# A change to a kernel

A Trainium2 kernel in raw Bass. Each change is traced through the code before it is run; then its result is given, and at the end why.

## The inputs

The reference program's inputs, by name, type and shape:

~~~text
x: float32 [8, 256, 128]
cond_8: float32 [8, 8]
L0_cond_weight: float32 [8, 128, 128]
L0_cond_mask: float32 [128, 128]
L0_cond_bias: float32 [128]
L0_ffn_gate_w: float32 [128, 8]
L0_ffn_Wg: float32 [8, 128, 352]
L0_ffn_Wu: float32 [8, 128, 352]
L0_ffn_Wd: float32 [8, 352, 128]
L0_ffn_Sg: float32 [128, 176]
L0_ffn_Su: float32 [128, 176]
L0_ffn_Sd: float32 [176, 128]
L1_cond_skill_gate: float32 [8, 128, 512]
L1_cond_skill_up: float32 [8, 128, 512]
L1_cond_skill_down: float32 [8, 512, 128]
L1_cond_shared_gate: float32 [128, 512]
L1_cond_shared_up: float32 [128, 512]
L1_cond_shared_down: float32 [512, 128]
L1_ffn_in_proj_w: float32 [384, 128]
L1_ffn_in_proj_b: float32 [384]
L1_ffn_out_proj_w: float32 [128, 128]
L1_ffn_out_proj_b: float32 [128]
L1_ffn_ln1_g: float32 [128]
L1_ffn_ln1_b: float32 [128]
L1_ffn_ln2_g: float32 [128]
L1_ffn_ln2_b: float32 [128]
L1_ffn_wg: float32 [128, 8]
L1_ffn_w1: float32 [8, 128, 512]
L1_ffn_b1: float32 [8, 512]
L1_ffn_w2: float32 [8, 512, 128]
L1_ffn_b2: float32 [8, 128]
~~~

## The kernel

This version passes the check below. Parts that the changes do not touch are left out, as marked.

~~~python
from contextlib import ExitStack
import concourse.bass as bass
from concourse import mybir
import numpy as np
ALU = mybir.AluOpType
ACT = mybir.ActivationFunctionType
AX = mybir.AxisListType
F32 = mybir.dt.float32
F32R = mybir.dt.float32r
F16 = mybir.dt.float16
BF16 = mybir.dt.bfloat16
I32 = mybir.dt.int32
U32 = mybir.dt.uint32
P = 128
B, N, D = 8, 256, 128
T = B * N
NT = T // P
E = 8
# ... lines 19 to 21 left out
SG_COLS = 2 * FA + 64 + FB
# ... lines 23 to 25 left out
H, HD = 4, 32
G, GN = 16, 16
SUB, SN = 4, 4
SUBT = 32
# ... lines 30 to 33 left out
EPS = 1e-5
TO_TILE = 1.5 * 2.0 ** 30
SKILL_SCALE = 1.0 / 12.0
BLK = 4
NB = NT // BLK
# ... lines 39 to 67 left out
def block_kernel(nc, xT_d, x_d, cond_d, condk_d, cw_d, cmask_d, cbias_d, vecs_d, const_d, gate_d, wgu_d, wd_d,
                 sgu_d, sd_d, wexp_d, wsh_d, w1_d, w2_d, b1_d, b2_d, wqkv_d, wo_d, bqkv_d, wg_d, cols1_d, out_d):
    with ExitStack() as ctx:
        def sb(name, shape, dt=F32):
            return ctx.enter_context(nc.sbuf_tensor(name, shape, dt))
        def sem(name):
            return ctx.enter_context(nc.semaphore(name))
        bank = [ctx.enter_context(nc.psum_tensor(f"bank{i}", [P, 512], F32)) for i in range(8)]
# ... lines 76 to 80 left out
        y_bc = sb("y_bc", [P, B * E])
        cw = sb("cw", [P, 2, E, P])
        condk = sb("condk", [P, 16 + SUBT])
        cbias = sb("cbias", [P, 1])
        vecs = sb("vecs", [P, 4, P])
        cbias_bc, bo_bc, g2_bc, n2_bc = (vecs[:, i, :] for i in range(4))
        const = sb("const", [P, CONST_W])
        gate_w = sb("gate_w", [P, E])
        sgu = sb("sgu", [P, SG_COLS])
        sd = sb("sd", [P, 2, D])
        wk = [sb(f"wk{k}", [P, 3 * F1]) for k in range(2)]
        wsh = sb("wsh", [P, 3 * F1])
# ... lines 93 to 98 left out
        wg = sb("wg", [P, E])
# ... lines 100 to 105 left out
        lg = sb("lg", [P, NT, E])
# ... lines 107 to 110 left out
        t8 = sb("t8", [P, NT, E])
# ... lines 112 to 137 left out
        cmask, kron = acts[:, 0], acts[:, 1]
# ... lines 139 to 152 left out
        cols1 = sb("cols1", [P, 2])
# ... lines 154 to 158 left out
        zS = h0r[:].rearrange("p t d -> p (t d)")
# ... lines 160 to 174 left out
        vv = xs
# ... lines 176 to 195 stand in the diff
        rowm = {n: sb(n + "_b", [P, P], BF16) for n in ("row_before", "row_same", "row_same_before")}
        tsum = sb("tsum", [P, E])
        tsum_b = sb("tsum_b", [P, G, E], BF16)
        exb = sb("exb", [P, G, E], BF16)
        gk = sb("gk", [P, G, E])
        sm1 = sb("sm1", [P, 6, G])
        gkT = sb("gkT", [P, P])
        base = xs
        macc = batches(acts[:, 0:2].rearrange("p a n -> p (a n)"))
        fin = batches(acts[:, 2:4].rearrange("p a n -> p (a n)"))
        nrm2 = batches(wk[0][:, 0:1024])
# ... lines 207 to 222 left out
        x1g = sb("x1g", [P, G, D])
        cblk = sb("cblk", [P, G, D])
        s_xT, s_cond, s_const, s_sh, s_exp0, s_fold, s_wsh, s_attw = (
# ... lines 226 to 232 stand in the diff
            sem(n) for n in ("cond_weights_in", "cond_mixer_ready", "cond_weights_masked", "cond_weights_product",
                             "cond_weights_by_vector", "cond_weights_by_scalar"))
        s_h0p, s_r0p, s_h0, s_h0r, s_h0st, s_lgp = (
            sem(n) for n in ("h0T_product", "h0_rows_turned", "h0T_ready",
                             "h0_rows_ready", "h0_rows_stored", "logits_product"))
        s_ssu, s_sde = sem("shared_up_copied"), sem("shared_down_copied")
        s_pool = sem("pool_chain")
        s_castb, s_taken, s_pre, s_dlt, s_edl, s_onehot, s_tab, s_slots = (
            sem(n) for n in ("constants_cast", "taken_ready", "prefix_product", "gap_ready",
                             "gap_exp", "onehots_ready", "slot_table_product", "slots_ready"))
        s_cd, s_ce, s_cr = sem("cond_gap_ready"), sem("cond_exp"), sem("cond_router_ready")
# ... lines 244 to 249 left out
        s_xg = [sem(f"xg_in{i}") for i in range(4)]
# ... lines 251 to 263 left out
        s_dhi = [sem(f"down_hi{k}") for k in range(3)]
        s_dlo = [sem(f"down_lo{k}") for k in range(2)]
        s_lo0, s_hhi, s_hlo = sem("first_lo"), sem("gemma_hid_hi"), sem("gemma_hid_lo")
        s_x1lo, s_b1w2 = sem("x1T_lo_ready"), sem("b1_w2_terms")
        s_gu1, s_gl, s_m1, s_dn, s_z = (
            sem(n) for n in ("gemma_gu", "gelu_ready", "gemma_hid", "gemma_down", "z_ready"))
        s_zs = sem("z_by_subgroup")
        s_kz0, s_bq, s_qkp, s_qk, s_kk, s_ka = (
            sem(n) for n in ("kz_zeroed", "bq_scaled", "qk_product", "q_ready", "keys_ready_vector", "keys_ready_scalar"))
        s_S, s_V, s_shift, s_vv, s_exp, s_rd, s_pn, s_pz, s_O = (
            sem(n) for n in ("scores_product", "v_product", "scores_shifted", "v_ready", "probs_exp",
# ... lines 275 to 291 stand in the diff
        shared_bank = [(0, 1, 2) if blk % 2 == 0 else (3, 6, 7) for blk in range(NB)]
        down_bank = lambda j: 0 if isinstance(j, int) and j == SLOT_TILES - 1 else 7
        block = ctx.enter_context(nc.Block())
        def store_out(engine, batches_of_groups, members, stored):
            for q in batches_of_groups:
                if q < NB - 1:
                    engine.wait_ge(s_fo, q + 1)
                for j in members:
                    g = BLK * q + j
                    if q == NB - 1:
                        engine.wait_ge(s_fov, j + 1)
# ... lines 303 to 323 stand in the diff
            sp.dma_start(b2[:], b2_d).then_inc(s_fold, 16)
            sp.dma_start(wsh[:], wsh_d).then_inc(s_wsh, 16)
            sp.dma_start(wqkv[:], wqkv_d).then_inc(s_attw, 16)
            sp.dma_start(wo[:], wo_d).then_inc(s_attw, 16)
# ... lines 328 to 333 stand in the diff
            sp.wait_ge(s_cr, 1)
# ... lines 335 to 364 left out
            with sp.Fori(0, B // 2 - 1) as bp:
                for u in range(2):
# ... lines 367 to 373 stand in the diff
            store_out(sp, range(0, NB - 2), range(BLK), s_fst)
# ... lines 375 to 378 left out
        def _(pool):
            nc.gpsimd.memset(hid[:], 0.0).then_inc(s_hpad, 1)
            pool.wait_ge(s_const, 16)
            nc.gpsimd.tensor_copy(before_b[:], K("before")).then_inc(s_castb, 1)
            nc.gpsimd.tensor_copy(ones_b[:], K("ones")).then_inc(s_castb, 1)
            nc.gpsimd.tensor_copy(ident_b[:], K("ident")).then_inc(s_castb, 1)
            nc.gpsimd.tensor_copy(mask_b[:], K("mask").unsqueeze(1).broadcast_to([P, H, P])).then_inc(s_castb, 1)
            for n in rowm:
                nc.gpsimd.tensor_copy(rowm[n][:], K(n)).then_inc(s_castb, 1)
# ... lines 388 to 394 stand in the diff
                nc.gpsimd.tensor_tensor(t, sdn[:, BLK * (blk % 2):BLK * (blk % 2) + BLK], t, ALU.add).then_inc(s_xs, 1)
            shared_rows = (slice(0, FA), slice(64, 64 + FB))
# ... lines 397 to 432 left out
            def split_lo(b, k, which, hi, lo, hi_ready, lo_ready):
                pool.wait_ge(hi_ready[k], b + 1)
                nc.gpsimd.tensor_tensor(lo[k][:], wk[k][:, which], hi[k][:].bitcast(F32), ALU.subtract).then_inc(lo_ready[k], 1)
# ... lines 436 to 439 left out
            for b in range(1, B):
                split_lo(b, 1, slice(0, 2 * F1), w_hi, w_lo, s_whi, s_wlo)
                for k in range(2):
                    split_lo(b, k, slice(2 * F1, 3 * F1), d_hi, d_lo, s_dhi, s_dlo)
                if b + 2 < B:
# ... lines 445 to 463 stand in the diff
                    link(nc.gpsimd.tensor_scalar(z, z, -0.5, 1.5, ALU.mult, ALU.add))
                    link(nc.gpsimd.tensor_tensor(w, w, z, ALU.mult))
            def rows(vec):
# ... lines 467 to 480 stand in the diff
                pool.wait_ge(s_part, E // 2 * (g + 1))
                t = part[:, g % 4 - 1:g % 4 + 1]
                link(nc.gpsimd.tensor_tensor(t[:, :, 0:2], t[:, :, 0:2], t[:, :, 2:4], ALU.add))
                nc.gpsimd.tensor_tensor(t[:, :, 0], t[:, :, 0], t[:, :, 1], ALU.add).then_inc(s_psum, 1)
                if g in (BLK + 1, 2 * BLK + 1, G - 1):
                    q = min(g // BLK - 1, NB - 2)
                    pool.wait_ge(s_seed2, q + 1)
                    scale_and_shift(q).then_inc(s_rs2, 1)
                if g % BLK == 3 and g > BLK:
                    q = g // BLK - 1
                    pool.wait_ge(s_nr2, BLK * (q + 1))
                    link(nc.gpsimd.tensor_tensor(nrg2[:, q % 2], nrm2[:, q % 2], rows(g2_bc), ALU.mult))
                    if q == 0:
                        pool.wait_ge(s_xb, 1)
                    if q >= 2:
                        pool.wait_ge(s_fst[q % 2], 16 * BLK * (q // 2))
# ... lines 497 to 505 stand in the diff
                                     bias=cbias[:]).then_inc(s_h0, 1)
# ... lines 507 to 514 left out
            act.wait_ge(s_small, 32)
# ... lines 516 to 654 left out
            act.wait_ge(s_dn, 6 * B)
# ... lines 656 to 662 stand in the diff
                act.wait_ge(s_qkp, blk + 1)
                nc.scalar.activation(qT[:, c], bank[2 * (blk % 2)][:], ACT.Identity,
                                     bias=bq_s[:], scale=HD ** -0.5).then_inc(s_qk, 1)
                act.wait_ge(s_kz0, G)
                for h in range(2):
                    a = HD * h
                    nc.scalar.activation(
                        kz[a:a + HD, BLK * blk:BLK * blk + BLK, :, h, :].rearrange("p g s k -> p (g s) k"),
                        bank[2 * (blk % 2) + 1][a:a + HD, :].rearrange("p (t k) -> p t k", k=HD),
                        ACT.Identity, bias=bqkv[a:a + HD, 1:2]).then_inc(s_ka, 1)
# ... lines 673 to 675 left out
            def exponent(blk):
                act.wait_ge(s_shift, blk + 1)
                t = pr[:, blk % 2].rearrange("p j k -> p (j k)")
                nc.scalar.activation(t, t, ACT.Exp).then_inc(s_exp, 1)
            def values_out(blk):
# ... lines 681 to 684 left out
                for s in range(SUB):
                    nc.scalar.activation(rows_of_s[:, :, s, :], bank[s][:, 0:P].rearrange("p (t n) -> p t n", n=SN), ACT.Identity,
# ... lines 687 to 700 stand in the diff
            exponent(0)
# ... lines 702 to 710 left out
            normalise1(0)
# ... lines 712 to 720 stand in the diff
            nc.scalar.activation(gkT[:], bank[3][:, 0:P], ACT.Copy).then_inc(s_gkT, 1)
            def normalise2(q):
                act.wait_ge(s_rs2, q + 1)
                if q >= 2:
# ... lines 725 to 731 stand in the diff
                                     bank[4 + blk][:].rearrange("p (g d) -> p g d", g=BLK), ACT.Copy).then_inc(s_base, 1)
            base_copy(0)
            act.wait_ge(s_gk, 1)
            for g in range(G):
                act.wait_ge(s_ym, g + 1)
                if g >= 4:
                    act.wait_ge(s_acc, g - 3)
                for e in range(E // 2):
                    nc.scalar.activation(part[:, g % 4, e], bank[2 * (g % 4) + 1][:, D * e:D * e + D], ACT.Copy,
                                         scale=gk[:, g, E // 2 + e:E // 2 + e + 1]).then_inc(s_part, 1)
# ... lines 742 to 751 left out
        def _(pe):
            ident = K("ident")
            mm = nc.tensor.matmul
# ... lines 755 to 759 left out
            def keep_warm(count, target, source):
                for _ in range(count):
                    mm(target[:], source[:, 0:P], source[:, 0:BLK * P], start=True, stop=True)
            mask_flat = mask_b[:].rearrange("p h k -> p (h k)")
            zeros = hid[:].rearrange("p a n -> p (a n)")
            def cond_weights():
                for i in range(2):
                    pe.wait_ge(s_cwm, i + 1)
                    for half in range(2):
                        for b in range(4):
                            for a in range(0, P, SUBT):
                                ins = mm(bank[6 + half][a:a + SUBT, P * b:P * b + P],
                                         kron[:, P * (2 * i + half) + SUBT * b:P * (2 * i + half) + SUBT * b + SUBT],
                                         cwm[:, i, 4 * a:4 * a + P], start=(i == 0 and b == 0), stop=(i == 1), skip_group_check=True)
                        if i == 1:
                            ins.then_inc(s_wp, 1)
            def h0_columns(blk):
                pe.wait_ge(s_wbv if blk < 2 else s_wba, blk % 2 + 1)
                for b in (2 * blk, 2 * blk + 1):
                    last = mm(bank[blk][:, N * (b % 2):N * (b % 2) + N], wbt[:, b, :], xT[:, N * b:N * b + N],
                              start=True, stop=True)
                last.then_inc(s_h0p, 1)
            def h0_of_tiles(blk):
                for i in range(BLK):
# ... lines 784 to 790 stand in the diff
            pe.wait_ge(s_xT, 16)
# ... lines 792 to 807 stand in the diff
                mm(bank[4][:, 128:256], before_b[:], taken[:].rearrange("p t e -> p (t e)"), start=True, stop=True)
                mm(bank[4][:, 256:384], ones_b[:], taken[:].rearrange("p t e -> p e t"),
# ... lines 810 to 819 left out
            def shared_down(blk):
# ... lines 821 to 826 left out
                for i in range(BLK):
                    mm(bank[5][:, P * i:P * i + P], sact[:, blk % 2, 0, P * i:P * i + P], sd[:, 0], start=True, stop=False)
                    last = mm(bank[5][:, P * i:P * i + P], sact[0:64 + FB, blk % 2, 1, P * i:P * i + P], sd[0:64 + FB, 1],
                              start=False, stop=True)
                last.then_inc(s_sdp, 1)
            def slot_table(k):
                pe.wait_ge(s_ohx, 1)
                pe.wait_ge(s_onehot, 2 * k + 3)
                for i in range(NT * k, NT * k + NT):
                    last = mm(bank[5][:, 0:SLOT_TILES], ohlo[:, :, i], ohhi[:, :, i], start=(i == 0), stop=(i == 2 * NT - 1),
# ... lines 837 to 849 stand in the diff
            slot_table(0)
            slot_table(1)
            pe.wait_ge(s_ssl, 5)
            keep_warm(1, bank[0], const)
            pe.wait_ge(s_slots, 1)
            shared_down(1)
            keep_warm(1, bank[0], const)
            shared_down(2)
            def turn_x(j, r4, ring, gathers):
                pe.wait_ge(s_xg[r4], gathers * 16)
# ... lines 860 to 938 left out
            def gemma_down(b, hh, first):
# ... lines 940 to 947 left out
                for c in range(2):
# ... lines 949 to 951 left out
                    mm(o, d_hi[k][:, a:a + P], hb_hi[:, hh % 2, n], start=(hh == 0 and c == 0), stop=False,
                       skip_group_check=True)
# ... lines 954 to 984 left out
            gemma_down(B - 1, 4, False)
# ... lines 986 to 992 stand in the diff
                    pe.wait_ge(s_qk, blk - 1)
# ... lines 994 to 996 left out
                for i in range(2):
                    last = mm(bank[2 * (blk % 2) + i][:], wqkv[:, D * i:D * i + D], zS[:, 512 * blk:512 * blk + 512],
# ... lines 999 to 1038 left out
            def project(q):
                if q < 2:
                    pe.wait_ge(s_vv, NB)
                if q >= 2:
                    pe.wait_ge(s_res, q - 1)
                for j in range(BLK):
                    mm(bank[4 + q % 2][:, P * j:P * j + P], group(zT, BLK * q + j), ident, start=(j == 0), stop=False,
                       skip_group_check=True)
                pe.wait_ge(s_ae, SUB * (q + 1))
                for j in range(BLK):
                    last = mm(bank[4 + q % 2][:, P * j:P * j + P], attT[:, q % 2, P * j:P * j + P], wo[:], start=False,
# ... lines 1050 to 1074 stand in the diff
            qkv(2)
# ... lines 1076 to 1080 left out
            project(0)
            values(1)
            project(1)
# ... lines 1084 to 1111 stand in the diff
            mm(bank[2][:, 0:P], rowm["row_same"][:], flat(exb), start=False, stop=False)
            mm(bank[2][:, 0:P], rowm["row_same_before"][:], flat(oh1b), start=False, stop=True).then_inc(s_loc, 1)
            keep_warm(3, bank[3], mask_flat)
            pe.wait_ge(s_gk, 1)
            pe.transpose(bank[3][:, 0:P], flat(gk), ident).then_inc(s_gkp, 1)
            pe.wait_ge(s_gkT, 1)
            pe.wait_ge(s_cblk, 1)
            for blk in range(NB):
                for j in range(BLK):
                    last = mm(bank[4 + blk][:, P * j:P * j + P], gkT[:], cblk[:, BLK * blk + j], start=False, stop=True,
                              skip_group_check=True)
# ... lines 1123 to 1133 left out
        def _(dve):
            v = nc.vector
            chain = [0]
            def link(ins):
                chain[0] += 1
                ins.then_inc(s_dve, 1)
                dve.wait_ge(s_dve, chain[0])
            def row(ap, n):
                return ap.unsqueeze(1).broadcast_to([P, n, ap.shape[-1]])
            def col(ap, n=E):
                return ap.unsqueeze(2).broadcast_to([P, ap.shape[-1], n])
            def first_max(vals, n, top, index, onehot, tmp, steps=K("iota")[:, 0:E]):
                link(v.tensor_reduce(top, vals, AX.X, ALU.max))
                link(v.tensor_tensor(tmp, vals, col(top), ALU.is_lt))
                link(v.scalar_tensor_tensor(out=tmp, in0=tmp, scalar=float(E), in1=row(steps, n),
                                            op0=ALU.mult, op1=ALU.add))
                link(v.tensor_reduce(index, tmp, AX.X, ALU.min))
                link(v.tensor_tensor(onehot, row(steps, n), col(index), ALU.is_equal))
# ... lines 1152 to 1184 stand in the diff
                            condk[:, 0:16].rearrange("p (c b) -> p c b", c=4).unsqueeze(3).broadcast_to([P, 4, 4, SUBT]),
                            condk[:, 16:].unsqueeze(1).unsqueeze(1).broadcast_to([P, 4, 4, SUBT]), ALU.mult).then_inc(s_kron, 1)
            raw = cw[:, 0].rearrange("p e d -> p (e d)").rearrange("p (a n) -> p a n", a=2)
            dve.wait_ge(s_cw, 32)
            for i in range(2):
                v.tensor_tensor(cwm[:, i], raw[:, i], cmask[:], ALU.mult).then_inc(s_cwm, 1)
            dve.wait_ge(s_wp, 1)
            for i in range(2):
                v.tensor_copy(wbt[:, 2 * i:2 * i + 2].rearrange("p b d -> p (b d)"), bank[6][:, N * i:N * i + N]).then_inc(s_wbv, 1)
            dve.wait_ge(s_small, 32)
            for blk in (1, 3):
                dve.wait_ge(s_h0p, blk + 1)
# ... lines 1197 to 1203 stand in the diff
            dve.wait_ge(s_lgp, NB + 1)
# ... lines 1205 to 1207 left out
            first_max(logit, NT, mtop[0][:], itop[0][:], oh[0][:], t8[:], steps)
            link(v.scalar_tensor_tensor(out=logit, in0=oh[0][:], scalar=-BIG, in1=logit, op0=ALU.mult, op1=ALU.add))
            first_max(logit, NT, mtop[1][:], itop[1][:], oh[1][:], t8[:], steps)
            v.tensor_tensor(taken[:], oh[0][:], oh[1][:], ALU.add).then_inc(s_taken, 1)
            v.tensor_tensor(dlt[:], mtop[1][:], mtop[0][:], ALU.subtract).then_inc(s_dlt, 1)
# ... lines 1213 to 1300 left out
            def b1_by_w2(e, c):
# ... lines 1302 to 1304 left out
                if c == 0:
                    ins = v.tensor_scalar(out, w2_rows, b1_col, None, ALU.mult)
                else:
# ... lines 1308 to 1314 stand in the diff
                xgT_copy(j + 1, (j + 1) % 2, j >= 1)
# ... lines 1316 to 1319 left out
            for j in range(4, 6):
# ... lines 1321 to 1326 stand in the diff
                    xgT_copy(j + 1, (u + 1) % 2, True)
# ... lines 1328 to 1336 left out
            def x1_row(b, par, stored):
# ... lines 1338 to 1345 left out
                for i in range(2):
                    t = b * 2 + i
                    dve.wait_ge(s_half, b * 2 + i + 1)
                    ins = v.scalar_tensor_tensor(out=x1t[:, par, i], in0=yg[:, par, i, 1], scalar=stored["p"](1, t),
# ... lines 1350 to 1378 left out
            def gemma_hid(b, hh, ring):
# ... lines 1380 to 1385 left out
                if k < 2:
                    w = cwt[:, k, b:b + 1] if isinstance(b, int) else cwt[:, k, bass.ds(b, 1)]
                    ins = v.scalar_tensor_tensor(out=hid_bank[hh % 2][:], in0=gl[:, hh % 2], scalar=w,
                                                 in1=bank[2 + hh % 2][:], op0=ALU.mult, op1=ALU.mult)
                else:
                    ins = v.tensor_tensor(hid_bank[hh % 2][:], gl[:, hh % 2], bank[2 + hh % 2][:], ALU.mult)
# ... lines 1392 to 1413 left out
            dve.sem_inc(s_x1, 1)
            x1_lo(0, 0)
            for k, raw in enumerate((*wk, wsh)):
                dve.wait_ge(s_dhi[k], 1)
                v.tensor_tensor(d_lo[k][:], raw[:, 2 * F1:], d_hi[k][:].bitcast(F32), ALU.subtract).then_inc(s_lo0, 1)
# ... lines 1419 to 1422 left out
                dve_row(bp * 2 + 1, 1, bp * 64 + 64, bp * 2 + 1)
# ... lines 1424 to 1430 stand in the diff
                dve.wait_ge(s_kz0, G)
# ... lines 1432 to 1438 left out
            def shift_scores(blk):
# ... lines 1440 to 1444 left out
                v.tensor_tensor(pr[:, blk % 2], scored, col(smax[:, blk % 2], HD), ALU.subtract).then_inc(s_shift, 1)
            def denominators(blk):
                dve.wait_ge(s_exp, blk + 1)
                link(v.tensor_reduce(den[:, blk % 2], pr[:, blk % 2], AX.X, ALU.add))
                v.reciprocal(rden[:, blk % 2], den[:, blk % 2]).then_inc(s_rd, 1)
            def turn_probs(blk):
                dve.wait_ge(s_pn, blk + 1)
                if blk >= 2:
                    dve.wait_ge(s_O, blk - 1)
# ... lines 1454 to 1474 stand in the diff
            keys_out(2)
# ... lines 1476 to 1486 left out
            residual(0)
# ... lines 1488 to 1501 stand in the diff
            by_e = oh1[:].rearrange("p g e -> p e g")
# ... lines 1503 to 1505 left out
            link(v.tensor_tensor(exb[:].rearrange("p g e -> p e g"), incl[:], tot[:], ALU.subtract))
            link(v.tensor_copy(tsum_b[:], row(incl[:, :, G - 1], G)))
            dve.sem_inc(s_oh1, 1)
# ... lines 1509 to 1518 left out
            for p in range(G // 2):
# ... lines 1520 to 1524 left out
                for e in range(E // 2):
                    for g in (2 * p, 2 * p + 1):
# ... lines 1527 to 1529 left out
                        ins = v.scalar_tensor_tensor(
# ... lines 1531 to 1533 left out
                        ins.then_inc(s_dve, 1)
                dve.wait_ge(s_psum, p + 1)
                for g in (2 * p, 2 * p + 1):
                    dve.wait_ge(s_dve, chain[0] - 1 + g % 2)
                    acc = macc[:, q % 2, g % BLK]
                    v.tensor_tensor(acc, acc, part[:, g % 4, 0], ALU.add).then_inc(s_acc, 1)
# ... lines 1540 to 1550 stand in the diff
                v.tensor_tensor(nrg2[:, q % 2, j], nrm2[:, q % 2, j], g2_bc, ALU.mult).then_inc(s_dve, 1)
                chain[0] += 1
            for j in range(BLK):
                dve.wait_ge(s_dve, chain[0] - BLK + 1 + j)
                v.tensor_tensor(fin[:, q % 2, j], nrg2[:, q % 2, j], x1g[:, BLK * q + j], ALU.add).then_inc(s_fov, 1)
def kernel(**a):
# ... lines 1557 to 1573 left out
    ins = {
# ... lines 1575 to 1614 left out
~~~

## The check

Each version is built for the chip and then run in the instruction-level simulator with its race detector on. The run must end, and the outputs must be finite and agree with the reference within bounds. A version can fail by a data race, a semaphore race, a deadlock, NaN or inf, wrong values, a read of memory that it has not written, or a refusal by the build. The simulator fills memory that was never written with NaN and refuses most reads of bytes that still belong to an earlier tile. The race detector takes semaphore waits and drains, with what follows from them, as order. Queue order serves between TensorE's matmuls and transposes, except in the row-tile case below; on another engine it does not order a compute instruction's write after an earlier compute instruction's read, whatever the distance. It also counts as data races, when nothing orders them, two engines on one PSUM bank and 32-partition quadrant, reads included; two matmuls from different row tiles of one tiling mode into one bank and quadrant; and two Pool instructions in which different Q7 cores both read or both write the same 16 partitions, the cores being counted from each operand's start partition. A wait on an engine's compute instruction covers its earlier compute instructions. Most reads of SBUF or PSUM bytes last written under another tensor's name are refused, padding included.

## Change 1, to the kernel above

~~~diff
--- before.py
+++ after.py
@@ -176,20 +176,23 @@
         def batches(buffer):
             return buffer.rearrange("p (a j d) -> p a j d", a=2, j=BLK)
         attT = wk[1][:, 0:1024].rearrange("p (a n) -> p a n", a=2)
-        res = batches(wsh[:, 0:1024])
+        def four_batches(buffer):
+            return buffer.rearrange("p (a j d) -> p a j d", a=NB, j=BLK)
+        res = four_batches(zS)
         prod_flat = prod[:].rearrange("p a e d -> p (a e d)")
-        nrm = batches(prod_flat[:, 0:1024])
+        nrm = four_batches(prod_flat)
         part = prod_flat.rearrange("p (a e d) -> p a e d", a=4, e=E // 2)
-        st1 = sb("st1", [P, 2, BLK, 6])
-        mv1 = sb("mv1", [P, 2, BLK, 2])
-        var_e = sb("var_e", [P, 2, BLK])
-        rs1 = sb("rs1", [P, 2, BLK])
-        newton = sb("newton", [P, 2, BLK])
-        half_var = sb("half_var", [P, 2, BLK])
+        st1 = sb("st1", [P, NB, BLK, 6])
+        mv1 = sb("mv1", [P, NB, BLK, 2])
+        var_e = sb("var_e", [P, NB, BLK])
+        rs1 = sb("rs1", [P, NB, BLK])
+        newton = sb("newton", [P, NB, BLK])
+        half_var = sb("half_var", [P, NB, BLK])
         warm = sb("warm", [P, 1])
-        shift1 = sb("shift1", [P, 2, BLK])
+        shift1 = sb("shift1", [P, NB, BLK])
         y1T = cw[:, :, :, :].rearrange("p a e d -> p (a e) d")
-        lg1 = lg
+        logits1 = bank[2][:, 0:G * E].rearrange("p (g e) -> p g e", g=G)
+        turn_bank = [bank[i] for i in (6, 7, 0, 1)]
         e1 = lgb
         oh1 = oh[0]
         oh1b = sb("oh1b", [P, G, E], BF16)
@@ -226,7 +229,7 @@
             sem(n) for n in ("xT_in", "cond_in", "const_in", "shared_in", "experts_in",
                              "fold_in", "gemma_shared_in", "attention_in"))
         s_dve = sem("dve_chain")
-        s_condk, s_small = sem("cond_values_in"), sem("small_in")
+        s_condk, s_small, s_sgu = sem("cond_values_in"), sem("small_in"), sem("shared_gate_up_in")
         s_h0v, s_sactv = sem("h0T_ready_vector"), sem("shared_act_vector")
         s_ohx = sem("tile_onehots_by_token")
         s_cw, s_kron, s_cwm, s_wp, s_wbv, s_wba = (
@@ -275,17 +278,17 @@
                              "rden_ready", "probs_scaled", "probs_turned", "o_product"))
         s_ae, s_Y, s_res, s_YT, s_yT = (
             sem(n) for n in ("attT_ready", "proj_product", "residual_ready", "y1_turned", "y1T_ready"))
-        s_seed, s_rs1, s_nr1, s_nr1v, s_xb, s_acc, s_seed2, s_rs2, s_nr2, s_fov = (
-            sem(n) for n in ("norm1_seed", "norm1_scale_ready", "norm1_scaled", "norm1_last_scaled",
+        s_seed, s_rs1, s_nr1, s_nr1v, s_yTv, s_xb, s_acc, s_seed2, s_rs2, s_nr2, s_fov = (
+            sem(n) for n in ("norm1_seed", "norm1_scale_ready", "norm1_scaled", "norm1_last_scaled", "y1T_last_ready",
                              "x1_plus_bias", "moe_accumulated", "norm2_seed", "norm2_scale_ready",
                              "norm2_scaled", "last_final_ready"))
         s_l1, s_gap1, s_e1, s_oh1, s_loc, s_gk, s_gkp, s_gkT, s_bp, s_base = (
             sem(n) for n in ("moe_logits", "moe_gap", "moe_exp", "moe_onehot", "moe_location",
                              "moe_gates", "gates_turned", "gatesT_ready", "bias_product",
                              "base_ready"))
-        s_x1g, s_cblk, s_ym, s_fo, s_lgc, s_part, s_psum = (
+        s_x1g, s_cblk, s_ym, s_fo, s_part, s_psum = (
             sem(n) for n in ("x1_grouped_in", "cblk_ready", "moe_product", "final_ready",
-                             "moe_logits_copied", "moe_parts_ready", "moe_parts_summed"))
+                             "moe_parts_ready", "moe_parts_summed"))
         s_fsta = sem("out_stored_by_scalar")
         s_fst = [sem(f"out_stored{i}") for i in range(2)]
         group = lambda ap, g: ap[:, P * g:P * g + P]
@@ -303,21 +306,25 @@
                     engine.dma_start(out_d[:, GN * g:GN * g + GN, :], fin[:, q % 2, j, :]).then_inc(stored[q % 2], 16)
         @block.sync
         def _(sp):
+            sp.dma_start(condk[:], condk_d).then_inc(s_condk, 16)
             sp.dma_start(cw[:, 0].rearrange("p e d -> p (e d)"), cw_d).then_inc(s_cw, 16)
-            sp.dma_start(cmask, cmask_d.unsqueeze(0).broadcast_to([P // SUBT, SUBT, 512])).then_inc(s_cw, 16)
+            for i in range(4):
+                sp.dma_start(cmask[SUBT * i:SUBT * i + SUBT], cmask_d).then_inc(s_cw, 16)
             sp.dma_start(xT[:], xT_d).then_inc(s_xT, 16)
+            sp.dma_start(cbias[:], cbias_d).then_inc(s_small, 16)
+            sp.dma_start(gate_w[:], gate_d).then_inc(s_small, 16)
             sp.dma_start(const[:], const_d).then_inc(s_const, 16)
-            sp.dma_start(y_bc[:], cond_d.rearrange("b e -> (b e)").partition_broadcast(P)).then_inc(s_cond, 16)
-            sp.dma_start(vecs[:], vecs_d.partition_broadcast(P)).then_inc(s_cond, 16)
-            sp.dma_start(sgu[:], sgu_d).then_inc(s_sh, 16)
+            sp.dma_start(sgu[:], sgu_d).then_inc(s_sgu, 16)
             sp.dma_start(sd[:], sd_d).then_inc(s_sh, 16)
             sp.dma_start(xs[:], x_d.rearrange("(t p) d -> p t d", p=P)).then_inc(s_sh, 16)
+            sp.dma_start(y_bc[:], cond_d.rearrange("b e -> (b e)").partition_broadcast(P)).then_inc(s_cond, 16)
             sp.dma_start(wgu[:], wgu_d).then_inc(s_exp0, 16)
             sp.dma_start(wd[:], wd_d).then_inc(s_exp0, 16)
             for blk in range(NB):
                 sp.wait_ge(s_h0r, blk + 1)
                 sp.dma_start(h0_rows[512 * blk:512 * blk + 512, :].rearrange("(t p) d -> p t d", p=P),
                              h0r[:, BLK * blk:BLK * blk + BLK, :]).then_inc(s_h0st, 16)
+            sp.wait_ge(s_xg[1], 16)
             sp.dma_start(w12in[:, 0], w1_d).then_inc(s_fold, 16)
             sp.dma_start(w12in[:, 1], w2_d).then_inc(s_fold, 16)
             sp.dma_start(b1[:], b1_d).then_inc(s_fold, 16)
@@ -328,6 +335,7 @@
             sp.dma_start(bqkv[:], bqkv_d).then_inc(s_attw, 16)
             sp.dma_start(wg[:], wg_d).then_inc(s_attw, 16)
             sp.dma_start(cols1[:], cols1_d).then_inc(s_attw, 16)
+            sp.dma_start(vecs[:], vecs_d.partition_broadcast(P)).then_inc(s_attw, 16)
             gate_up_part, down_part = slice(0, 2 * F1), slice(2 * F1, 3 * F1)
             def load_skill(e, k, part, loaded):
                 sp.dma_start(wk[k][:, part], wexp_d[bass.ds(e, 1), :, part].rearrange("a p n -> (a p) n")).then_inc(loaded, 16)
@@ -367,7 +375,7 @@
                     row_traffic(bp * 2 + u + 1, (u + 1) % 2)
             row_traffic(B - 1, 1)
             sp.wait_ge(s_x1st, 16 * B)
-            sp.wait_ge(s_dn, 6 * B)
+            sp.wait_ge(s_gu1, 6 * B - 2)
             for l in range(B):
                 sp.dma_start(x1g[GN * l:GN * l + GN, :, :],
                              x1_rows[N * l:N * l + N, :].rearrange("(g n) d -> n g d", n=GN)).then_inc(s_x1g, 16)
@@ -388,7 +396,7 @@
             for k in range(2):
                 nc.gpsimd.tensor_copy(step_h[k], K("iota")[:, 64 * k:64 * k + 64].unsqueeze(2).broadcast_to([P, 64, 2 * NT])).then_inc(s_castb, 1)
             nc.gpsimd.tensor_copy(token_h[:], K("token").unsqueeze(1).broadcast_to([P, 2, NT])).then_inc(s_castb, 1)
-            pool.wait_ge(s_sh, 48)
+            pool.wait_ge(s_sh, 32)
             def shared_xs(blk):
                 pool.wait_ge(s_sde, blk + 1)
                 t = xs[:, BLK * blk:BLK * blk + BLK]
@@ -445,19 +453,20 @@
                     gather_results(b + 2)
                 for g in range((b - 1) * G // (B - 1), b * G // (B - 1)):
                     nc.gpsimd.memset(kz[:, g], 0.0).then_inc(s_kz0, 1)
+            pool.wait_ge(s_x1g, 16 * B)
+            pool.wait_ge(s_attw, 96)
+            nc.gpsimd.tensor_tensor(x1g[:], x1g[:], n2_bc.unsqueeze(1).broadcast_to([P, G, D]), ALU.add).then_inc(s_xb, 1)
             pool.wait_ge(s_cge, 1)
-            pool.wait_ge(s_dn, 6 * B)
+            pool.wait_ge(s_gu1, 6 * B)
             nc.gpsimd.tensor_tensor(cblk[:], c_ge[:].unsqueeze(1).broadcast_to([P, G, D]),
                                     K("own_group").unsqueeze(2).broadcast_to([P, G, D]), ALU.mult).then_inc(s_cblk, 1)
-            pool.wait_ge(s_x1g, 16 * B)
-            nc.gpsimd.tensor_tensor(x1g[:], x1g[:], n2_bc.unsqueeze(1).broadcast_to([P, G, D]), ALU.add).then_inc(s_xb, 1)
             chain = [0]
             def link(ins):
                 chain[0] += 1
                 ins.then_inc(s_pool, 1)
                 pool.wait_ge(s_pool, chain[0])
             def newton_steps(q):
-                w, z, v = rs1[:, q % 2], newton[:, q % 2], var_e[:, q % 2]
+                w, z, v = rs1[:, q], newton[:, q], var_e[:, q]
                 for _ in range(3):
                     link(nc.gpsimd.tensor_tensor(z, w, w, ALU.mult))
                     link(nc.gpsimd.tensor_tensor(z, z, v, ALU.mult))
@@ -467,14 +476,14 @@
                 return vec.unsqueeze(1).broadcast_to([P, BLK, D])
             def scale_and_shift(q):
                 newton_steps(q)
-                link(nc.gpsimd.tensor_tensor(shift1[:, q % 2], mv1[:, q % 2, :, 0], rs1[:, q % 2], ALU.mult))
-                return nc.gpsimd.tensor_scalar(shift1[:, q % 2], shift1[:, q % 2], -1.0, None, ALU.mult)
+                link(nc.gpsimd.tensor_tensor(shift1[:, q], mv1[:, q, :, 0], rs1[:, q], ALU.mult))
+                return nc.gpsimd.tensor_scalar(shift1[:, q], shift1[:, q], -1.0, None, ALU.mult)
             for blk in range(NB):
                 pool.wait_ge(s_rd, blk + 1)
                 t = pr[:, blk % 2]
                 nc.gpsimd.tensor_tensor(t, t, rden[:, blk % 2].unsqueeze(2).broadcast_to([P, BLK * H, HD]),
                                         ALU.mult).then_inc(s_pn, 1)
-            for q in range(NB - 1):
+            for q in range(NB // 2):
                 pool.wait_ge(s_seed, q + 1)
                 scale_and_shift(q).then_inc(s_rs1, 1)
             for g in range(1, G, 2):
@@ -497,9 +506,6 @@
                     nc.gpsimd.tensor_tensor(fin[:, q % 2], nrg2[:, q % 2], x1g[:, BLK * q:BLK * q + BLK], ALU.add).then_inc(s_fo, 1)
         @block.scalar
         def _(act):
-            act.dma_start(condk[:], condk_d).then_inc(s_condk, 16)
-            act.dma_start(cbias[:], cbias_d).then_inc(s_small, 16)
-            act.dma_start(gate_w[:], gate_d).then_inc(s_small, 16)
             def h0T_out(blk):
                 act.wait_ge(s_h0p, blk + 1)
                 nc.scalar.activation(h0T[:, 512 * blk:512 * blk + 512], bank[blk][:], ACT.Identity,
@@ -656,7 +662,7 @@
             nc.scalar.activation(subgroup_columns(B - 1), bank[4][:, 0:N].rearrange("p (t n) -> p t n", n=SN),
                                  ACT.Copy).then_inc(s_zs, 1)
             z_copy(B - 1)
-            act.wait_ge(s_attw, 80)
+            act.wait_ge(s_attw, 96)
             act.wait_ge(s_bq, 1)
             def qkv_out(blk):
                 c = slice(512 * blk, 512 * blk + 512)
@@ -687,14 +693,12 @@
                                          bias=bqkv[:, 2:3]).then_inc(s_ae, 1)
             def normalise1(q):
                 act.wait_ge(s_rs1, q + 1)
-                if q >= 2:
-                    act.wait_ge(s_YT, q - 1)
                 for j in range(BLK):
-                    nc.scalar.activation(nrm[:, q % 2, j], res[:, q % 2, j], ACT.Identity,
-                                         bias=shift1[:, q % 2, j:j + 1], scale=rs1[:, q % 2, j:j + 1]).then_inc(s_nr1, 1)
+                    nc.scalar.activation(nrm[:, q, j], res[:, q, j], ACT.Identity,
+                                         bias=shift1[:, q, j:j + 1], scale=rs1[:, q, j:j + 1]).then_inc(s_nr1, 1)
             def y1T_out(q):
                 act.wait_ge(s_YT, q + 1)
-                nc.scalar.activation(y1T[:, BLK * q:BLK * q + BLK], bank[6 + q % 2][:].rearrange("p (g k) -> p g k", g=BLK),
+                nc.scalar.activation(y1T[:, BLK * q:BLK * q + BLK], turn_bank[q][:].rearrange("p (g k) -> p g k", g=BLK),
                                      ACT.Identity, bias=cols1[:, 1:2], scale=cols1[:, 0:1]).then_inc(s_yT, 1)
             qkv_out(0)
             qkv_out(1)
@@ -712,9 +716,7 @@
             y1T_out(0)
             normalise1(1)
             y1T_out(1)
-            normalise1(2)
             y1T_out(2)
-            y1T_out(3)
             act.wait_ge(s_gap1, 1)
             nc.scalar.activation(e1[:], t8[:], ACT.Exp).then_inc(s_e1, 1)
             act.wait_ge(s_gkp, 1)
@@ -725,7 +727,7 @@
                     act.wait_ge(s_fo, q - 1)
                 for j in range(BLK):
                     nc.scalar.activation(nrm2[:, q % 2, j], macc[:, q % 2, j], ACT.Identity,
-                                         bias=shift1[:, q % 2, j:j + 1], scale=rs1[:, q % 2, j:j + 1]).then_inc(s_nr2, 1)
+                                         bias=shift1[:, q, j:j + 1], scale=rs1[:, q, j:j + 1]).then_inc(s_nr2, 1)
             def base_copy(blk):
                 act.wait_ge(s_bp, blk + 1)
                 nc.scalar.activation(base[:, BLK * blk:BLK * blk + BLK],
@@ -784,7 +786,7 @@
                     last = pe.transpose(row_bank[blk][:, P * i:P * i + P], group(h0T, BLK * blk + i), ident)
                 last.then_inc(s_r0p, 1)
             pe.wait_ge(s_hpad, 1)
-            keep_warm(3, bank[5], zeros)
+            keep_warm(4, bank[5], zeros)
             pe.wait_ge(s_kron, 1)
             cond_weights()
             keep_warm(1, bank[5], zeros)
@@ -792,16 +794,20 @@
             h0_columns(0)
             h0_columns(1)
             pe.wait_ge(s_small, 32)
+            h0_columns(2)
             logits(0)
-            h0_columns(2)
+            h0_columns(3)
             logits(1)
-            h0_columns(3)
+            keep_warm(1, bank[5], zeros)
             logits(2)
             logits(3)
             pe.wait_ge(s_const, 16)
             mm(bank[4][:, 480:480 + E], ident, K("iota")[:, 0:E], start=True, stop=True).then_inc(s_lgp, 1)
-            for blk in range(NB):
-                h0_of_tiles(blk)
+            h0_of_tiles(0)
+            h0_of_tiles(1)
+            keep_warm(1, bank[5], zeros)
+            h0_of_tiles(2)
+            h0_of_tiles(3)
             def prefixes():
                 pe.wait_ge(s_castb, 4 + len(rowm))
                 pe.wait_ge(s_taken, 1)
@@ -837,13 +843,14 @@
                               skip_group_check=True)
                 if k == 1:
                     last.then_inc(s_tab, 1)
-            pe.wait_ge(s_sh, 48)
+            pe.wait_ge(s_sgu, 16)
             pe.wait_ge(s_h0r, 1)
             shared_gu(0)
             prefixes()
             pe.wait_ge(s_h0r, NB)
             shared_gu(1)
             shared_gu(2)
+            pe.wait_ge(s_sh, 32)
             shared_down(0)
             shared_gu(3)
             pe.wait_ge(s_sde, 1)
@@ -986,7 +993,7 @@
             keep_warm(5, bank[6], mask_flat)
             gemma_down(B - 1, 5, False)
             keep_warm(3, bank[6], mask_flat)
-            pe.wait_ge(s_attw, 80)
+            pe.wait_ge(s_attw, 96)
             pe.wait_ge(s_zs, B)
             def qkv(blk):
                 if blk >= 2:
@@ -1050,25 +1057,28 @@
                               stop=True, skip_group_check=True)
                 last.then_inc(s_Y, 1)
             def turn_y(q):
-                if q < NB - 1:
+                if q < 2:
                     pe.wait_ge(s_nr1, BLK * (q + 1))
+                    pe.wait_ge(s_shift, q + 3)
                 else:
-                    keep_warm(8, bank[2], mask_flat)
-                    pe.wait_ge(s_nr1v, 1)
-                if q < 2:
-                    pe.wait_ge(s_shift, q + 3)
-                if q >= 2:
-                    pe.wait_ge(s_lgc, q - 1)
+                    pe.wait_ge(s_nr1v, q - 1)
                 for j in range(BLK):
-                    last = pe.transpose(bank[6 + q % 2][:, P * j:P * j + P], nrm[:, q % 2, j], ident)
+                    last = pe.transpose(turn_bank[q][:, P * j:P * j + P], nrm[:, q, j], ident)
                 last.then_inc(s_YT, 1)
             def router(q):
-                if q == NB - 1:
-                    keep_warm(3, bank[2], mask_flat)
-                pe.wait_ge(s_yT, q + 1)
+                if q < NB - 1:
+                    pe.wait_ge(s_yT, q + 1)
+                else:
+                    pe.wait_ge(s_yTv, 1)
                 for g in range(BLK * q, BLK * q + BLK):
-                    last = mm(bank[6 + q % 2][:, E * (g % BLK):E * (g % BLK) + E], y1T[:, g], wg[:], start=True, stop=True)
+                    last = mm(logits1[:, g], y1T[:, g], wg[:], start=True, stop=True)
                 last.then_inc(s_l1, 1)
+            def base_rows(q):
+                if q < 2:
+                    pe.wait_ge(s_res, q + 3)
+                for j in range(BLK):
+                    mm(bank[4 + q][:, P * j:P * j + P], y1T[:, BLK * q + j], ident, start=(j == 0), stop=False,
+                       skip_group_check=True)
             qkv(0)
             qkv(1)
             scores(0)
@@ -1084,28 +1094,27 @@
             values(2)
             project(2)
             values(3)
+            project(3)
+            keep_warm(2, bank[3], mask_flat)
             turn_y(0)
-            project(3)
+            keep_warm(2, bank[3], mask_flat)
             router(0)
+            base_rows(0)
             turn_y(1)
+            keep_warm(2, bank[3], mask_flat)
             router(1)
             turn_y(2)
+            turn_y(3)
             router(2)
-            turn_y(3)
+            keep_warm(1, bank[3], mask_flat)
             router(3)
             def moe_product(g):
                 for i in range(2):
                     last = mm(bank[2 * (g % 4) + i][:], y1T[:, g], W12[:, 512 * i:512 * i + 512], start=True, stop=True)
                 last.then_inc(s_ym, 1)
             moe_product(0)
-            for g in range(G):
-                if g == 0:
-                    pe.wait_ge(s_res, NB)
-                    pe.wait_ge(s_lgc, NB - 1)
-                if g == G - BLK:
-                    pe.wait_ge(s_lgc, NB)
-                mm(bank[4 + g // BLK][:, P * (g % BLK):P * (g % BLK) + P], y1T[:, g], ident, start=(g % BLK == 0), stop=False,
-                   skip_group_check=True)
+            for q in range(1, NB):
+                base_rows(q)
             pe.wait_ge(s_oh1, 1)
             flat = lambda t: t[:].rearrange("p g e -> p (g e)")
             mm(bank[2][:, 0:P], rowm["row_before"][:], flat(tsum_b), start=True, stop=False)
@@ -1152,33 +1161,34 @@
             def row_stats(src, q):
                 for j in range(BLK):
                     chain[0] += 1
-                    v.bn_stats(st1[:, q % 2, j], src[:, q % 2, j]).then_inc(s_dve, 1)
+                    v.bn_stats(st1[:, q, j], src[:, j]).then_inc(s_dve, 1)
                 return chain[0]
             def row_moments(q, stats):
                 dve.wait_ge(s_dve, stats)
                 for j in range(BLK):
-                    ins = v.bn_aggr(mv1[:, q % 2, j], st1[:, q % 2, j])
-                link(ins)
+                    ins = v.bn_aggr(mv1[:, q, j], st1[:, q, j])
                 chain[0] += 1
-                v.tensor_scalar(var_e[:, q % 2], mv1[:, q % 2, :, 1], EPS, None, ALU.add).then_inc(s_dve, 1)
+                ins.then_inc(s_dve, 1)
                 return chain[0]
-            def first_guess(q, variances):
-                dve.wait_ge(s_dve, variances)
-                w = rs1[:, q % 2]
-                link(v.tensor_scalar(w.bitcast(I32), var_e[:, q % 2].bitcast(I32), 1, None, ALU.logical_shift_right))
+            def first_guess(qs, aggregated):
+                dve.wait_ge(s_dve, aggregated)
+                w = rs1[:, qs]
+                link(v.tensor_scalar(var_e[:, qs], mv1[:, qs, :, 1], EPS, None, ALU.add))
+                link(v.tensor_scalar(w.bitcast(I32), var_e[:, qs].bitcast(I32), 1, None, ALU.logical_shift_right))
                 return v.tensor_scalar(w.bitcast(I32), w.bitcast(I32), -1.0, float(0x5f3759df), ALU.mult, ALU.add)
             def moments(src, q):
-                return first_guess(q, row_moments(q, row_stats(src, q)))
-            def last_normalise(src, out, q):
-                w, z, h = rs1[:, q % 2], newton[:, q % 2], half_var[:, q % 2]
-                link(v.tensor_scalar(h, var_e[:, q % 2], -0.5, None, ALU.mult))
+                return first_guess(slice(q, q + 1), row_moments(q, row_stats(src, q)))
+            def scales(qs):
+                w, z, h = rs1[:, qs], newton[:, qs], half_var[:, qs]
+                link(v.tensor_scalar(h, var_e[:, qs], -0.5, None, ALU.mult))
                 for _ in range(3):
                     link(v.tensor_tensor(z, w, w, ALU.mult))
                     link(v.tensor_tensor(z, z, h, ALU.mult))
                     link(v.scalar_tensor_tensor(out=w, in0=z, scalar=1.5, in1=w, op0=ALU.add, op1=ALU.mult))
+            def normalise(src, out, q):
                 for j in range(BLK):
-                    ins = v.tensor_scalar(out[:, q % 2, j], src[:, q % 2, j], mv1[:, q % 2, j, 0:1],
-                                          rs1[:, q % 2, j:j + 1], ALU.subtract, ALU.mult)
+                    ins = v.tensor_scalar(out[:, j], src[:, j], mv1[:, q, j, 0:1], rs1[:, q, j:j + 1],
+                                          ALU.subtract, ALU.mult)
                 return ins
             dve.wait_ge(s_condk, 16)
             v.tensor_tensor(kron.rearrange("p (c b t) -> p c b t", c=4, b=4),
@@ -1197,7 +1207,7 @@
                 v.tensor_scalar(h0T[:, 512 * blk:512 * blk + 512], bank[blk][:], cbias[:, 0:1], None, ALU.add).then_inc(s_h0v, 1)
             v.memset(sact[0:64, :, 1], 0.0).then_inc(s_dve, 1)
             chain[0] += 1
-            dve.wait_ge(s_cond, 32)
+            dve.wait_ge(s_cond, 16)
             yv = y_bc[:].rearrange("p (b e) -> p b e", b=B)
             link(v.tensor_reduce(cs[:, 0], yv, AX.X, ALU.max))
             v.tensor_tensor(cd[:], yv, col(cs[:, 0]), ALU.subtract).then_inc(s_cd, 1)
@@ -1308,7 +1318,6 @@
                     dve.wait_ge(s_b1w2, e * C2 + c)
                     ins = v.scalar_tensor_tensor(out=out, in0=w2_rows, scalar=b1_col, in1=out, op0=ALU.mult, op1=ALU.add)
                 ins.then_inc(s_b1w2, 1)
-            dve.wait_ge(s_fold, 64)
             dve.wait_ge(s_hpad, 1)
             xgT_copy(0, 0, False)
             for j in range(4):
@@ -1321,6 +1330,7 @@
                 xgT_copy(j + 1, (j + 1) % 2, True)
                 hidden(j, j % 2, True)
                 y_copy(j - 2, j - 2, None)
+            dve.wait_ge(s_fold, 64)
             with dve.Fori(1, ROUNDS - 1) as jj:
                 for u in range(4):
                     j = jj * 4 + (u + 2)
@@ -1424,7 +1434,7 @@
             dve_row(B - 2, 0, 64 * (B // 2), B - 2)
             dve_row(B - 1, 1, None, None, last=True)
             hid_lo(B - 1, 5, True)
-            dve.wait_ge(s_attw, 80)
+            dve.wait_ge(s_attw, 96)
             v.tensor_scalar(bq_s[:], bqkv[:, 0:1], HD ** -0.5, None, ALU.mult).then_inc(s_bq, 1)
             def keys_out(blk):
                 dve.wait_ge(s_qkp, blk + 1)
@@ -1454,21 +1464,16 @@
                 v.transpose(turned[:, blk % 2], pr[:, blk % 2]).then_inc(s_pz, 1)
             def residual(q):
                 dve.wait_ge(s_Y, q + 1)
-                if q >= 2:
-                    dve.wait_ge(s_nr1, BLK * (q - 1))
-                link(v.tensor_tensor(res[:, q % 2], bank[4 + q % 2][:].rearrange("p (g d) -> p g d", g=BLK),
-                                     row(bo_bc, BLK), ALU.add))
-                dve.sem_inc(s_res, 1)
-                if q < NB - 1:
-                    moments(res, q).then_inc(s_seed, 1)
+                v.tensor_tensor(res[:, q], bank[4 + q % 2][:].rearrange("p (g d) -> p g d", g=BLK),
+                                row(bo_bc, BLK), ALU.add).then_inc(s_res, 1)
+                dve.wait_ge(s_res, q + 1)
+                if q < 2:
+                    moments(res[:, q], q).then_inc(s_seed, 1)
                 else:
-                    link(moments(res, q))
-                    dve.wait_ge(s_YT, NB - 2)
-                    last_normalise(res, nrm, q).then_inc(s_nr1v, 1)
-            def logits_out(q):
-                dve.wait_ge(s_l1, q + 1)
-                v.tensor_copy(lg1[:, BLK * q:BLK * q + BLK], bank[6 + q % 2][:, 0:BLK * E].rearrange(
-                    "p (g e) -> p g e", g=BLK)).then_inc(s_lgc, 1)
+                    aggregated = row_moments(q, row_stats(res[:, q], q))
+                    if q == NB - 1:
+                        link(first_guess(slice(2, NB), aggregated))
+                        scales(slice(2, NB))
             keys_out(0)
             keys_out(1)
             shift_scores(0)
@@ -1488,14 +1493,15 @@
             turn_probs(3)
             residual(1)
             residual(2)
-            logits_out(0)
             residual(3)
-            logits_out(1)
-            logits_out(2)
-            logits_out(3)
-            dve.wait_ge(s_lgc, NB)
-            link(v.tensor_reduce(sm1[:, 0], lg1[:], AX.X, ALU.max))
-            v.tensor_tensor(t8[:], lg1[:], col(sm1[:, 0]), ALU.subtract).then_inc(s_gap1, 1)
+            for q in (2, 3):
+                normalise(res[:, q], nrm[:, q], q).then_inc(s_nr1v, 1)
+            dve.wait_ge(s_YT, NB)
+            v.tensor_scalar(y1T[:, 3 * BLK:], turn_bank[3][:].rearrange("p (g k) -> p g k", g=BLK), cols1[:, 0:1], cols1[:, 1:2],
+                            ALU.mult, ALU.add).then_inc(s_yTv, 1)
+            dve.wait_ge(s_l1, NB)
+            link(v.tensor_reduce(sm1[:, 0], logits1, AX.X, ALU.max))
+            v.tensor_tensor(t8[:], logits1, col(sm1[:, 0]), ALU.subtract).then_inc(s_gap1, 1)
             dve.wait_ge(s_e1, 1)
             first_max(e1[:], G, sm1[:, 1], sm1[:, 2], oh1[:], Q[:])
             link(v.tensor_copy(oh1b[:], oh1[:]))
@@ -1540,11 +1546,12 @@
                 if p % 2:
                     dve.wait_ge(s_acc, 2 * p + 2)
                     if q < NB - 1:
-                        moments(macc, q).then_inc(s_seed2, 1)
-            link(moments(macc, NB - 1))
+                        moments(macc[:, q % 2], q).then_inc(s_seed2, 1)
             q = NB - 1
+            link(moments(macc[:, q % 2], q))
+            scales(slice(q, q + 1))
             dve.wait_ge(s_fo, q - 1)
-            link(last_normalise(macc, nrm2, q))
+            link(normalise(macc[:, q % 2], nrm2[:, q % 2], q))
             dve.wait_ge(s_fst[q % 2], 16 * BLK * (q // 2))
             dve.wait_ge(s_xb, 1)
             for j in range(BLK):
~~~

### Trace

1. The diff, hunk by hunk.
 - Buffers: `res` becomes a four-batch view of `zS`, and `nrm` a four-batch view of `prod_flat`. The norm statistics grow from 2 to `NB` slots. `logits1` is in `bank[2]`, `turn_bank` is banks 6, 7, 0, 1, and `lg1` goes.
 - Semaphores: `s_sgu` and `s_yTv` are new; `s_lgc` goes.
 - SP queue: `condk`, `cbias` and `gate_w` move in from the scalar queue. `cmask` becomes four DMAs on `s_cw`. `sgu` goes to `s_sgu` and `vecs` to `s_attw`. A wait on `s_xg[1]` precedes the fold loads. The `x1g` loads wait on `s_gu1`.
 - Pool: `s_sh` 32; the `x1g` add moves before `cblk`; slots are `q`; two norm-1 batches.
 - ACT: three DMAs leave; `s_attw` 96; `normalise1(2)` and `y1T_out(3)` go.
 - PE: h0 and logits order, `keep_warm` counts, split `s_sgu`/`s_sh` waits, `turn_y`, `router`, `base_rows`.
 - DVE: `first_guess`, `scales` and `normalise` are split; `s_cond` 16; the `s_fold` wait moves; `s_attw` 96; last turn and logits are read from PSUM.

2. Space: st1 goes from 48 to 96 floats, and the other statistics add about 24 to 32 bytes or so each. The growth is a few hundred bytes per partition, so no sum is needed.

3. `res` over `zS`. DVE writes `res[:, q]` after `dve.wait_ge(s_Y, q + 1)`. The printed PE readers of `zS` are the `qkv` matmuls, before `project(0)` in PE's order. Could `residual(0)` overwrite a column still being read? The Trainium skill's TensorE page says that MATMULs start and complete in program order, so the `s_Y` increment covers them. Any value product from `zS` precedes project too, which waits `s_vv` NB. Closed.

4. `nrm` over all of `prod_flat`, shared with `part`. ACT writes `part[:, 0]` after `act.wait_ge(s_ym, 1)`; `moe_product(0)` is behind all four `turn_y` on PE, which read `nrm`. `nrm[:, 2:4]` is written by DVE and read by `turn_y(2)` and `(3)` after `pe.wait_ge(s_nr1v, q - 1)`, values 1 and 2. Closed.

5. PSUM banks of the router tail. `turn_y(2)` writes bank 0 and `turn_y(3)` bank 1. Their last ACT readers are `values_out`, covered by `project(3)`'s `pe.wait_ge(s_ae, SUB * (q + 1))` = 16, which stands before `turn_y(0)` in the new order. That also frees bank 3 for `keep_warm` and bank 2 for `logits1`. `moe_product(0)` overwrites banks 0 and 1. ACT's read of bank 0 is covered by `router(2)`'s wait for `s_yT` 3, and DVE's read of bank 1 by `s_yTv` 1. `base_rows(0)` and `(1)` write banks 4 and 5 after `s_res` 3 and 4, whose increments are on the reading instructions. `base_rows(2)` and `(3)` write banks 6 and 7 after `s_yT` 1 and 2. DVE reads `logits1` after `s_l1` 4. The next writer of bank 2 waits `s_oh1`, behind those reads. Closed.

6. Attention counts: `s_attw` now gets wqkv, wo, bqkv, wg, cols1 and vecs, 6 × 16 = 96, and every printed wait says 96. `s_sh` gets sd and xs, 32, waits 32. `s_sgu` gets 16, waits 16. `s_cond` gets y_bc, 16, waits 16. `s_small` still gets 32. `s_fold` still gets four DMAs, 64. Each of these totals equals its wait.

7. `s_cw` is the remaining one. The new increments are `cw[:, 0]` (16) and `for i in range(4): sp.dma_start(cmask[SUBT * i:SUBT * i + SUBT], cmask_d).then_inc(s_cw, 16)` (64), 80 in total. The old total was 32. The waiter on DVE is outside every hunk and is printed: `dve.wait_ge(s_cw, 32)`, followed by `v.tensor_tensor(cwm[:, i], raw[:, i], cmask[:], ALU.mult)` over all 128 partitions. Does some hunk raise it? The DVE hunk ends at old line 1184 with the `kron` product and the next begins at 1197, with equal line counts between (1185 to 1196 old, 1195 to 1206 new). The wait stays at 32.

8. Does another wait make up the difference? Before it DVE waits only `s_condk` 16 and what is printed around it. `condk` is an earlier DMA on the same queue and says nothing about later ones. The Trainium skill's DMA page states that completion is not FIFO per issuing engine, and that two DMAs in flight on one semaphore can fill a count with a later DMA's early increments. So 32 of 80 can come from any two of the five, or from parts of several: cw and the first quarter, or two quarters of `cmask` with `cw` still arriving. All five are issued back to back with no wait between them.

9. Consequence: `cwm[:, 0]` reads `raw[:, 0]` and four quarters of `cmask`, of which only 32 increments' worth are accounted for. Three `cmask` transfers have no order against that read, and which two are ordered is not determined. The wait itself is one that different increments can meet, and later increments of the same semaphore are unordered with it. That is met at the wait, before the DVE read of the bytes; the read is a data race besides, and on a slow transfer would take unwritten bytes.

10. Remaining places, briefly. `sp.wait_ge(s_xg[1], 16)` holds the fold loads until the first ring-1 gather. DVE's `s_fold` wait moved behind its first turns and hidden tiles, so it no longer holds DVE before that gather; the gather lines are left out. `first_guess(slice(2, NB), aggregated)` reads `mv1[:, 2:4]` after the chain count of batch 3's last `bn_aggr`, which covers batch 2. `sm1[:, 0]` is linked before the subtract. `v.tensor_scalar(y1T[:, 3 * BLK:], ...)` takes one PSUM tensor input and two fp32 pointer scalars from `cols1`, loaded under `s_attw`, which is legal. The Pool add of `n2_bc` waits `s_attw` 96 and so has `vecs`. No reader of `cbias_bc` is printed.

11. Weighing. The attention tail and norm rework close on their waits. The deciding fault is near the kernel's start: `s_cw` rises to 80 in five unordered DMA completions while `dve.wait_ge(s_cw, 32)` is unchanged. It holds on every schedule, since no edge orders the five with the wait. It can be reported as an ambiguous wait or as a data race on `cmask`/`cw`; the wait is met first, so a semaphore race is forecast, with a data race the near alternative.

Verdict before the run: it fails with a semaphore race (chance of passing: 4 in 100).

### Result

The version failed with a semaphore race.

~~~text
SemaphoreRace: DVE (I-5694) waits for semaphore $115 cond_weights_in >= 32, which can be met by SP (I-53) (incremented it to 16), SP (I-54) (incremented it to 32) and also by SP (I-56) (incremented it to 64), SP (I-57) (incremented it to 80): on hardware the wait may pass after either.
~~~

## Trying a fix

Steps 7 to 9 found it. Semaphore $115, `cond_weights_in`, is `s_cw`; I-5694 is its DVE wait for 32. SP's I-53 and I-54 reach 32, I-56 and I-57 reach 64 and 80, the total of `cw` and four `cmask` loads. The wait must demand all 80.

~~~diff
--- before.py
+++ after.py
@@ -1196,5 +1196,5 @@
                             condk[:, 16:].unsqueeze(1).unsqueeze(1).broadcast_to([P, 4, 4, SUBT]), ALU.mult).then_inc(s_kron, 1)
             raw = cw[:, 0].rearrange("p e d -> p (e d)").rearrange("p (a n) -> p a n", a=2)
-            dve.wait_ge(s_cw, 32)
+            dve.wait_ge(s_cw, 80)
             for i in range(2):
                 v.tensor_tensor(cwm[:, i], raw[:, i], cmask[:], ALU.mult).then_inc(s_cwm, 1)
~~~

With 80 demanded, only all five completions satisfy the wait, so no uncounted increment remains and both `cw` and every `cmask` quarter precede the products. All five loads are issued without a wait, so no deadlock arises. The other printed totals agree. Lines left out of the print, and the banks that the added `keep_warm` calls share, could still hide a second fault; these are the smaller risk. Chance of passing: 89 in 100.

The patched version passed the check.

The run confirms that `dve.wait_ge(s_cw, 80)` removes the semaphore race and that no second fault the check finds was behind it; the patched version was not run on a chip. The patch cures the fault: the wait now covers all five loads that the products read. It takes back no part of the change, and no other printed wait needs mending. The risks named for left-out lines were guesses, and none showed as a failure.

## Why change 1 failed

The rule that the message applies is that a count must not be reachable by increments beyond those it is meant to cover, unless these are ordered after the wait or after the increments that the wait counted. The Trainium skill's DMA page gives the reason: completion is not FIFO per issuing engine. Before the change 32 was the full total, so no surplus increment existed.

A chip would be exposed too (not run): past 32, the `cwm[:, i]` products may read parts of `cw` or `cmask` that have not landed.

The trace in hindsight. Steps 7 and 8 decided the case and hold.

Step 9 is loose where it says "Three `cmask` transfers have no order against that read": none of the five is individually ordered before it, as its next words half admit and step 8 shows.

Step 2's growth recounts as 48 more floats for `st1`, 16 for `mv1` and 8 for each of the five smaller tiles, which makes 104 floats or 416 bytes. "A few hundred bytes" holds, but "24 to 32 bytes or so each" is wrong for `mv1`, which adds 64 bytes; the five smaller tiles add 32 each.

The patched version, with only the wait altered, shows that the places of steps 3 to 6 and 10 hid no fault that the check finds. Step 10 had left the `gather` lines unseen.

To carry over. When a change splits a load or adds one on a semaphore, recount the total and compare it with every wait on that semaphore, including waits that stand outside the diff. A wait for less than the total is sound where the remaining increments are ordered after it or after the increments it counted.
